# A change to a kernel

A Trainium2 kernel in Tile for eight cores. Each change is traced through the code before it is run; then its result is given, and at the end why.

## The inputs

From the reference program:

~~~python
kernel_name = 'mk_conv_seq_d1_conv_nhwc128_r2_d59a15'
~~~

The reference program's inputs, by name, type and shape, before any split over the cores:

~~~text
x: bfloat16 [32, 32, 32, 64]
L0_conv_ln1_g: bfloat16 [64]
L0_conv_ln1_b: bfloat16 [64]
L0_conv_qkv_w: bfloat16 [64, 192]
L0_conv_qkv_b: bfloat16 [192]
L0_conv_proj_w: bfloat16 [64, 64]
L0_conv_proj_b: bfloat16 [64]
L0_conv_rpb: bfloat16 [225, 4]
L0_conv_ln2_g: bfloat16 [64]
L0_conv_ln2_b: bfloat16 [64]
L0_conv_fc1_w: bfloat16 [64, 256]
L0_conv_fc1_b: bfloat16 [256]
L0_conv_fc2_w: bfloat16 [256, 64]
L0_conv_fc2_b: bfloat16 [64]
~~~

## The kernel

This version passes the check below.

~~~python
import functools
import ml_dtypes
import numpy as np
from concourse import bass, mybir
from concourse.libnrt import (
    PhysicalAddress,
    get_dma_mask_from_physical,
    logical_to_physical_core_id,
)
BF = mybir.dt.bfloat16
F32 = mybir.dt.float32
I32 = mybir.dt.int32
AF = mybir.ActivationFunctionType
ALU = mybir.AluOpType
AX = mybir.AxisListType
ENG = mybir.EngineType
ORDER = """
bn0a DVE; bn0b DVE; c0 DVE; pw0 ACT; wg POOL; W S 1 1; pq PE 0; xn0 DVE; bn1b DVE; qb ACT; pt PE 1; tr0 PE 2;
bn1a DVE; tab ACT; pc PE 3; wqk ACT; pv_ PE 0; tabm POOL; c1 DVE; pw1 ACT; xt0 DVE; W S 1 3; k0 PE 1;
xn1 DVE; bv ACT; q0 PE 2; wv ACT; v0 PE 0; ke0 ACT; ve0 ACT; bn2b DVE; W S 1 1; tr1 PE 3; bn2a DVE; xt1 DVE;
m00 ACT; c2 DVE; W S 1 1; pb PE 1; q1 PE 0; bfin ACT; m01 DVE; k1 PE 3; pw2 ACT; xn2 DVE; v1 PE 1; qe1 ACT;
ke1 ACT; s01 PE 0; bn3b DVE; m11 POOL; ve1 ACT; m10 DVE; tr2 PE 2; xt2 DVE; e01 ACT; s00 PE 1; xb0 POOL;
k2 PE 0; bn3a DVE; c3 DVE; q2 PE 3; s10 PE 0; e00 ACT; ke2 DVE; pw3 POOL; v2 PE 1; qe2 DVE; e10 ACT;
pv0 PE 2 0; m20 DVE; m21 DVE; rz0 DVE; s11 PE 1; xn3 POOL; ve2 ACT; s21 PE 0; on0 DVE; e11 ACT; tr3 PE 3;
xb1 POOL; xt3 DVE; ot0 PE 1; pv1 PE 0 2; e21 ACT; w1g POOL; k3 PE 3; oc0 ACT; s20 PE 1; rz1 DVE; on1 DVE;
ke3 ACT; xb2 POOL; q3 PE 1; p1 PE 3; e20 ACT; qe3 DVE; xb3 POOL; ot1 PE 0; rs0 PE 2; m31 DVE; w1c ACT;
pv2 PE 1 3; m30 POOL; oc1 ACT; b20b DVE; rs1 PE 0; b20a DVE; d0 DVE; px0 POOL; s30 PE 0; rz2 DVE; b21a DVE;
s31 PE 1; b21b DVE; d1 DVE; e30 ACT; on2 DVE; xh0 DVE; e31 ACT; v3 PE 1; ot2 PE 3; tt0 PE 2; TBL ACT;
px1 POOL; oc2 DVE; ht0 DVE; rs2 PE 3; xh1 DVE; f101 PE 0; f100 PE 1; b22a DVE; ve3 ACT; tt1 PE 2; b22b DVE;
pv3 PE 0 1; g010 ACT; d2 DVE; ht1 DVE; px2 POOL; g011 ACT; rz3 DVE; rf00 PE 2; g000 ACT; f110 PE 0; fl DVE;
f2000 PE; g001 ACT; f2010 PE; on3 DVE; f111 PE 1; g10 ACT; fi00 DVE; xh2 DVE; flp PE 0; rf1 PE 1; ot3 PE 2;
g11 ACT; flc DVE; oc3 DVE; f210 PE; tt2 PE 3; ht2 ACT; f211 PE; rs3 PE 0; IF IF; fi1 DVE; b23a DVE;
f120 PE 0; b23b DVE; g20 ACT; f121 PE 1; d3 DVE; rf01 PE 2; n30 DVE; n31 DVE; f2001 PE; f2011 PE; g21 ACT;
n32 DVE; n33 DVE; n34 DVE; n35 DVE; rf2 PE 3; n36 DVE; f220 PE; fi01 DVE; xh3 DVE; f221 PE; tt3 PE 2;
fi2 DVE; ht3 DVE; rf30 PE 3; f130 PE 0; g300 ACT; f131 PE 1; rf31 PE 2; g310 ACT; f2300 PE; f2310 PE;
g301 ACT; f2301 PE; fi30 DVE; g311 ACT; f2311 PE; fi31 DVE
""".replace("\n", " ").split(";")
EPS = 1e-5
NEG = -1.0e9
def input_shard_spec():
    return {"x": (("core_a", "core_b", "hbm"), None, None, None)}
def _consts():
    ident = np.eye(128, dtype=np.float32)
    fwd = np.zeros((128, 128), np.float32)
    for cp in range(2):
        for s in range(2):
            for v in range(4):
                for r in range(8):
                    h = (8 * v + r + 4) % 32
                    fwd[(cp * 2 + s) * 32 + h, ((v * 2 + s) * 2 + cp) * 8 + r] = 1.0
    pa = np.zeros((128, 128), np.float32)
    pb = np.zeros((128, 128), np.float32)
    for u in range(2):
        for c in range(8):
            for r in range(8):
                row = u * 64 + c * 8 + r
                col = ((c % 4) * 2 + c // 4) * 2 + u
                pa[row, col * 8 + r] = 1.0
                hi = 0 if r >= 4 else 1
                pb[row, (hi * 16 + col) * 4 + r % 4] = 1.0
    dup = np.zeros((128, 128), np.float32)
    for j in range(2):
        for k in range(64):
            dup[64 * j + k, k] = dup[64 * j + k, 64 + k] = 1.0
    cen = np.zeros((128, 128), np.float32)
    for u in range(2):
        cen[64 * u:64 * u + 64, 64 * u:64 * u + 64] = np.eye(64) - 1.0 / 64
    sel = np.zeros((128, 8, 8, 8), np.float32)
    for rq in range(8):
        for c in range(8):
            for r in range(8):
                sel[(7 - c) * 15 + rq + 7 - r, rq, c, r] = 1.0
    qm = np.zeros((128, 2), np.float32)
    s = (np.arange(128) // 16) % 2
    qm[:, 0] = s == 0
    qm[:, 1] = s == 1
    mk = np.zeros((2, 8, 8, 2, 2, 8, 8), np.float32)
    i = np.arange(8) >= 4
    dif = i[:, None] != i[None, :]
    for cm in range(2):
        for rm in range(2):
            cd = dif[None, :, None, :, None] & bool(cm)
            rd = dif[None, None, :, None, :] & bool(rm)
            mk[:, :, :, cm, rm] = np.where(cd | rd, NEG, 0.0)
    return [("cen", cen), ("fwd", fwd), ("qm", qm), ("dup", dup), ("mk", mk.reshape(128, 256)),
            ("sel", sel.reshape(128, 512)), ("pa", pa), ("pb", pb), ("ident", ident)]
def kernel(tc, ins, outs):
    nc = tc.nc
    PE, DVE, ACT, POOL, SP = nc.tensor, nc.vector, nc.scalar, nc.gpsimd, nc.sync
    x = ins["x"]
    out = outs[0]
    def dram(name):
        return ins["L0_conv_" + name]
    def vec(name, pattern):
        a = dram(name)
        a = a[:, :] if len(a.shape) == 2 else a[:]
        return bass.AP(a.tensor, a.offset, pattern)
    def before(first, second):
        tc.add_manual_dep(second.ins, first.ins.name,
                          mybir.DependencyInfo(mybir.DependencyClass.NoSync, mybir.DependencyReason.DATA),
                          reason="engine order")
    with (
        tc.sbuf_pool(name="cst", bufs=1) as cst,
        tc.psum_pool(name="ps", bufs=1) as psS,
        tc.psum_pool(name="pa", bufs=1) as psA,
    ):
        parts = _consts()
        blob = np.concatenate([p for _, p in parts], axis=1).astype(ml_dtypes.bfloat16)
        cdram = nc.inline_tensor(blob, name="cdram")
        groups = [("cen", "fwd", "qm"), ("dup", "mk", "sel"), ("pa", "pb", "ident")]
        C, cdma, o = {}, [], 0
        for g in groups:
            n = sum(p.shape[1] for nm, p in parts if nm in g)
            t = cst.tile([128, n], BF, name="k_" + g[0])
            cdma.append((t, o, n))
            k = 0
            for nm, p in parts:
                if nm in g:
                    C[nm] = t[:, k:k + p.shape[1]]
                    k += p.shape[1]
            o += n
        def load_const(eng, i):
            t, o_, n_ = cdma[i]
            eng.dma_start(out=t[:], in_=cdram[:, o_:o_ + n_])
        zz = cst.tile([128, 512], BF, name="zz")
        DVE.memset(zz[:], 0.0)
        ACT.preload_act_table_set("natural_log_exp_and_others")
        xs = [cst.tile([128, 2, 4, 64], BF, name=f"xs{n}") for n in range(4)]
        xp = [cst.tile([128, 2, 4, 64], BF, name=f"xp{n}") for n in range(4)]
        qkvw = cst.tile([128, 192], BF, name="qkvw")
        colb = cst.tile([128, 4], BF, name="colb")
        rows = cst.tile([1, 512], BF, name="rows")
        T0 = cst.tile([120, 32], BF, name="T0")
        wpb = cst.tile([128, 2, 64], BF, name="wpb")
        w1 = cst.tile([128, 256], BF, name="w1")
        w2 = cst.tile([128, 2, 64], BF, name="w2")
        b2c = cst.tile([128, 64], BF, name="b2c")
        ones = cst.tile([1, 128], BF, name="ones")
        DVE.memset(ones[:], 1.0)
        eps64 = cst.tile([128, 1], F32, name="eps64")
        DVE.memset(eps64[:], 64 * EPS)
        oneb = cst.tile([128, 1], BF, name="oneb")
        DVE.memset(oneb[:], 1.0)
        mhalf = cst.tile([128, 1], F32, name="mhalf")
        DVE.memset(mhalf[:], -0.5)
        wqk = cst.tile([128, 2, 2, 2, 32], BF, name="wqk")
        DVE.memset(wqk[:], 0.0)
        wv = cst.tile([128, 2, 64], BF, name="wv")
        DVE.memset(wv[:], 0.0)
        POOL.memset(wpb[:], 0.0)
        vt = [cst.tile([128, 4, 2, 4, 17], BF, name=f"vt{n}") for n in range(4)]
        def load_xs(eng, n, cp, s):
            w0 = (8 * n + 4 + 4 * cp) % 32
            eng.dma_start(out=xs[n][64 * cp + 32 * s:64 * cp + 32 * s + 32].rearrange("p u c k -> p u (c k)"),
                          in_=x[2 * s:2 * s + 2, :, w0:w0 + 4, :].rearrange("u h w c -> h u (w c)"))
        def load_xp(eng, n, cp):
            w0 = (8 * n + 4 + 4 * cp) % 32
            eng.dma_start(out=xp[n][64 * cp:64 * cp + 64].rearrange("p s c k -> p s (c k)"),
                          in_=x[:, :, w0:w0 + 4, :].rearrange("(s u) h w c -> (u h) s (w c)", s=2))
        for cp in range(2):
            for s in range(2):
                load_xs(SP, 0, cp, s)
        POOL.dma_start(out=colb[:, 0:1], in_=vec("ln1_g", [[0, 2], [1, 64], [1, 1]]))
        POOL.dma_start(out=colb[:, 1:2], in_=vec("ln1_b", [[0, 2], [1, 64], [1, 1]]))
        POOL.dma_start(out=rows[0:1, 0:192], in_=vec("qkv_b", [[192, 1], [1, 192]]))
        POOL.dma_start(out=T0[:], in_=vec("rpb", [[4, 8], [60, 15], [1, 32]]))
        SP.dma_start(out=qkvw[:], in_=vec("qkv_w", [[0, 2], [192, 64], [1, 192]]))
        load_const(SP, 0)
        load_const(SP, 1)
        for n in (1, 2):
            for cp in range(2):
                for s in range(2):
                    load_xs(SP, n, cp, s)
        load_const(SP, 2)
        for s in range(2):
            SP.dma_start(out=wpb[64 * s:64 * s + 64, s, :], in_=dram("proj_w")[:, :])
        SP.dma_start(out=rows[0:1, 192:256], in_=vec("proj_b", [[64, 1], [1, 64]]))
        for cp in range(2):
            for s in range(2):
                load_xs(SP, 3, cp, s)
        for cp in range(2):
            load_xp(SP, 0, cp)
        SP.dma_start(out=w1[:], in_=vec("fc1_w", [[0, 2], [256, 64], [1, 256]]))
        SP.dma_start(out=colb[:, 2:3], in_=vec("ln2_g", [[0, 2], [1, 64], [1, 1]]))
        SP.dma_start(out=colb[:, 3:4], in_=vec("ln2_b", [[0, 2], [1, 64], [1, 1]]))
        SP.dma_start(out=rows[0:1, 256:512], in_=vec("fc1_b", [[256, 1], [1, 256]]))
        for n in (1, 2):
            for cp in range(2):
                load_xp(SP, n, cp)
        SP.dma_start(out=w2[:], in_=dram("fc2_w")[:, :].rearrange("(t f) c -> f t c", t=2))
        SP.dma_start(out=b2c[:], in_=vec("fc2_b", [[0, 128], [1, 64]]))
        for cp in range(2):
            load_xp(SP, 3, cp)
        for n in range(4):
            POOL.memset(vt[n][:, :, :, :, 16:17], 1.0)
        def warm(n):
            pw = psS.tile([128, 2, 512], F32, name="pw", tag="S0")
            for _ in range(n):
                PE.matmul(pw[:, 0], lhsT=zz[:, 0:128], rhs=zz[:], start=True, stop=True)
        R = {}
        def tA(slot, shape, dt, nm):
            return psA.tile(shape, dt, name=nm, tag=f"A{slot}")
        def tS(slot, shape, dt, nm):
            return psS.tile(shape, dt, name=nm, tag=f"S{slot}")
        names = [step.split() for step in ORDER]
        pos = {w[0]: i for i, w in enumerate(names) if w[0] != "W"}
        reader = {"rs": "xh", "tt": "ht", "ot": "oc", "rf": "fi"}
        busy = {"A": set(), "S": set()}
        live = set()
        after = [w[0] for w in names[pos["IF"]:]]
        for w in names[:pos["IF"]]:
            key, last = w[0], None
            if key[:2] in reader and key[2:].isdigit():
                last = reader[key[:2]] + key[2:]
            elif key[:2] == "f1":
                last = "g" + key[2:]
            if last and any(k.startswith(last) for k in after):
                busy["S" if key[:2] == "f1" else "A"].add(int(w[2]))
                live.add(key)
        freeA = min(set(range(4)) - busy["A"])
        freeS = min(set(range(2)) - busy["S"])
        replaying = [False]
        def own(key, kind, sl, shape, dt, nm):
            if replaying[0] and key in live:
                return R[key]
            sl = (freeS if kind == "S" else freeA) if replaying[0] else sl[0]
            R[key] = (tS if kind == "S" else tA)(sl, shape, dt, nm)
            return R[key]
        colf = cst.tile([128, 4], F32, name="colf")
        qm = cst.tile([128, 2], F32, name="qm")
        qb = cst.tile([128, 1], F32, name="qb")
        qm4 = cst.tile([128, 2], F32, name="qm4")
        qbm = cst.tile([128, 2], F32, name="qbm")
        DIRECT = (0,)
        nt = [cst.tile([128, 8], F32, name=f"nt{i}") for i in range(2)]
        tab = cst.tile([128, 2, 2, 2, 64], BF, name="tab")
        wg = cst.tile([128, 192], BF, name="wg")
        bfin = cst.tile([128, 64], BF, name="bfin")
        w1g = cst.tile([128, 256], BF, name="w1g")
        w1c = cst.tile([128, 256], BF, name="w1c")
        b1c = cst.tile([128, 2], F32, name="b1c")
        bv = cst.tile([64, 1], BF, name="bv")
        rzall = cst.tile([128, 4, 2, 16], F32, name="rzall")
        def per_unit(shape, nm, dt=BF):
            return [cst.tile(shape, dt, name=f"{nm}{n}") for n in range(4)]
        XTs = per_unit([128, 16, 4, 8], "XT")
        OTs = per_unit([128, 16, 32], "OT")
        xns = per_unit([128, 4, 2, 64], "xn")
        Qts = per_unit([128, 2, 512], "Qt")
        Qfs = per_unit([128, 512], "Qf")
        Kts = per_unit([128, 512], "Kt")
        PTs = per_unit([128, 2, 2, 4, 2, 64], "PT")
        Ons = per_unit([128, 4, 2, 4, 16], "On")
        xb = per_unit([128, 2, 4, 64], "xb")
        xhs = per_unit([128, 4, 2, 64], "xh")
        HTs = per_unit([128, 4, 128], "HT")
        Gs = per_unit([128, 2, 2, 4, 128], "G")
        fins = per_unit([128, 2, 4, 64], "fin")
        sts = [per_unit([128, 4, 6], f"st{k}", F32) for k in range(2)]
        small = [[per_unit([128, 8], f"sm{k}{i}", F32) for i in range(3)] for k in range(2)]
        def s_wg(e, sl):
            POOL.tensor_copy(out=colf[:, 0:1], in_=colb[:, 0:1])
            POOL.tensor_tensor(out=wg[:], in0=qkvw[:], in1=colf[:, 0:1].broadcast_to([128, 192]), op=ALU.mult)
            POOL.tensor_copy(out=qm[:], in_=C["qm"])
            POOL.tensor_scalar(out=qm4[:], in0=qm[:], scalar1=0.25, scalar2=None, op0=ALU.mult)
        def s_pc(e, sl):
            R["pc"] = tA(sl[0], [128, 512], F32, "pc")
            PE.matmul(R["pc"][:, 0:192], lhsT=C["cen"], rhs=wg[:], start=True, stop=True)
        def s_wqk(e, sl):
            for u in range(2):
                us = slice(64 * u, 64 * u + 64)
                ACT.mul(wqk[us, :, :, u, :], R["pc"][us, 0:128].rearrange("p (k j c) -> p k j c", k=2, j=2), 8.0)
        def s_wv(e, sl):
            for u in range(2):
                us = slice(64 * u, 64 * u + 64)
                ACT.mul(wv[us, u, :], R["pc"][us, 128:192], 8.0)
        def s_pq(e, sl):
            pq = R["pq"] = tA(sl[0], [128, 512], F32, "pq")
            for j in range(2):
                for u in range(2):
                    o_ = slice(64 * j + 32 * u, 64 * j + 32 * u + 32)
                    PE.matmul(pq[o_, 0:1], lhsT=qkvw[0:64, 32 * j:32 * j + 32], rhs=colb[0:64, 1:2],
                              start=True, stop=False)
                    PE.matmul(pq[o_, 0:1], lhsT=rows[0:1, 32 * j:32 * j + 32], rhs=ones[0:1, 0:1],
                              start=False, stop=True)
        def s_qb(e, sl):
            ACT.mul(qb[:], R["pq"][:, 0:1], 0.25)
            for h2 in range(2):
                ACT.mul(qbm[:, h2:h2 + 1], R["pq"][:, 0:1], qm4[:, h2:h2 + 1])
        def s_pt(e, sl):
            pt = R["pt"] = tA(sl[0], [128, 8, 32], F32, "pt")
            for rq in range(8):
                for u in range(2):
                    PE.matmul(pt[64 * u:64 * u + 64, rq, :], lhsT=C["sel"][0:120, 64 * rq:64 * rq + 64],
                              rhs=T0[:], start=True, stop=True)
        def s_tab(e, sl):
            for j in range(2):
                ACT.copy(tab[64 * j:64 * j + 64, 0, 0].rearrange("p h (c r) -> p h c r", c=8),
                         R["pt"][64 * j:64 * j + 64].rearrange("p r (c h) -> p h c r", h=4)[:, 2 * j:2 * j + 2])
        def s_tabm(e, sl):
            for cm, rm in ((0, 1), (1, 0), (1, 1)):
                POOL.tensor_tensor(
                    out=tab[:, cm, rm], in0=tab[:, 0, 0],
                    in1=C["mk"][:, (cm * 2 + rm) * 64:(cm * 2 + rm + 1) * 64].unsqueeze(1).broadcast_to([128, 2, 64]),
                    op=ALU.add,
                )
        def s_pv_(e, sl):
            p = R["pv_"] = tA(sl[0], [128, 512], F32, "pv_")
            PE.matmul(p[0:64, 0:1], lhsT=qkvw[0:64, 128:192], rhs=colb[0:64, 1:2], start=True, stop=False)
            PE.matmul(p[0:64, 0:1], lhsT=rows[0:1, 128:192], rhs=ones[0:1, 0:1], start=False, stop=True)
        def s_bv(e, sl):
            ACT.copy(bv[:], R["pv_"][0:64, 0:1])
        def s_pb(e, sl):
            p = R["pb"] = tA(sl[0], [128, 512], F32, "pb")
            PE.matmul(p[:, 0:64], lhsT=bv[:].broadcast_to([64, 128]), rhs=wpb[0:64, 0, :], start=True, stop=False)
            PE.matmul(p[:, 0:64], lhsT=ones[:], rhs=rows[0:1, 192:256], start=False, stop=True)
        def s_bfin(e, sl):
            ACT.copy(bfin[:], R["pb"][:, 0:64])
        def s_w1g(e, sl):
            POOL.tensor_copy(out=colf[:, 2:3], in_=colb[:, 2:3])
            POOL.tensor_tensor(out=w1g[:], in0=w1[:], in1=colf[:, 2:3].broadcast_to([128, 256]), op=ALU.mult)
        def s_p1(e, sl):
            p1 = R["p1"] = tA(sl[0], [128, 512], F32, "p1")
            PE.matmul(p1[:, 0:256], lhsT=C["cen"], rhs=w1g[:], start=True, stop=True)
            for t in range(2):
                PE.matmul(p1[:, 256 + t:257 + t], lhsT=w1[0:64, 128 * t:128 * t + 128], rhs=colb[0:64, 3:4],
                          start=True, stop=False)
                PE.matmul(p1[:, 256 + t:257 + t], lhsT=rows[0:1, 256 + 128 * t:384 + 128 * t], rhs=ones[0:1, 0:1],
                          start=False, stop=True)
        def s_w1c(e, sl):
            ACT.mul(w1c[:], R["p1"][:, 0:256], 8.0)
            ACT.copy(b1c[:], R["p1"][:, 256:258])
        def m2(st):
            return st[:].rearrange("p c (g t) -> p c g t", t=3)[:, :, :, 2]
        def rstd(e, st, sm):
            vv, lg, rs = sm
            if e == "ACT":
                ACT.activation(lg[:].rearrange("p (c g) -> p c g", g=2), m2(st), AF.Ln, bias=eps64[:])
                ACT.activation(rs[:], lg[:], AF.Exp, scale=-0.5)
            else:
                POOL.tensor_tensor(out=rs[:], in0=vv[:], in1=mhalf[:].broadcast_to([128, 8]), op=ALU.pow)
        def addeps(st, sm):
            DVE.tensor_scalar(out=sm[0][:].rearrange("p (c g) -> p c g", g=2), in0=m2(st), scalar1=64 * EPS,
                              scalar2=None, op0=ALU.add)
        def sm_of(k, n):
            return [small[k][i][n] for i in range(3)]
        def copy(e, out_, in_):
            if e == "DVE":
                DVE.tensor_copy(out=out_.bitcast(I32), in_=in_.bitcast(I32))
            else:
                ACT.copy(out_, in_)
        def u_bn(n, half, e, sl):
            for c in range(2 * half, 2 * half + 2):
                DVE.bn_stats(out=sts[0][n][:, c, :], in_=xs[n][:, :, c, :].rearrange("p u k -> p k u"))
        def u_xn(n, e, sl):
            eng = POOL if e == "POOL" else DVE
            eng.tensor_tensor(out=xns[n][:].rearrange("p c u k -> p u c k"), in0=xs[n][:],
                              in1=small[0][2][n][:].rearrange("p (c u) -> p u c", u=2).unsqueeze(3)
                              .broadcast_to([128, 2, 4, 64]), op=ALU.mult)
        def u_tr(n, e, sl):
            p = R["tr", n] = tA(sl[0], [128, 4, 128], BF, "ptr")
            for c in range(4):
                PE.transpose(p[:, c, :], xns[n][:, c].rearrange("p a k -> p (a k)"), C["fwd"])
        def u_xt(n, e, sl):
            copy(e, XTs[n][:], R["tr", n][:].rearrange("q c (w r) -> q w c r", r=8))
        def qkmm(n, k, e, sl):
            p = R["qk"[k], n] = tA(sl[0], [128, 512], F32, "pqk")
            PE.matmul(p[:], lhsT=wqk[:, k].rearrange("p a b c -> p (a b c)"),
                      rhs=XTs[n][:].rearrange("q w c r -> q (w c r)"), start=True, stop=True)
        def u_qe(n, e, sl):
            if e == "ACT":
                ACT.activation(Qfs[n][:], R["q", n][:], AF.Identity, bias=qb[:], scale=0.25)
            else:
                DVE.tensor_scalar(out=Qfs[n][:], in0=R["q", n][:], scalar1=0.25, scalar2=qb[:], op0=ALU.mult,
                                  op1=ALU.add)
        def u_m(n, h2, e, sl):
            if n in DIRECT:
                if e == "ACT":
                    ACT.activation(Qts[n][:, h2, :], R["q", n][:], AF.Identity, bias=qbm[:, h2:h2 + 1],
                                   scale=qm4[:, h2:h2 + 1])
                else:
                    DVE.tensor_scalar(out=Qts[n][:, h2, :], in0=R["q", n][:], scalar1=qm4[:, h2:h2 + 1],
                                      scalar2=qbm[:, h2:h2 + 1], op0=ALU.mult, op1=ALU.add)
            elif e == "DVE":
                DVE.tensor_scalar(out=Qts[n][:, h2, :], in0=Qfs[n][:], scalar1=qm[:, h2:h2 + 1], scalar2=None,
                                  op0=ALU.mult)
            else:
                POOL.tensor_tensor(out=Qts[n][:, h2, :], in0=Qfs[n][:], in1=qm[:, h2:h2 + 1].broadcast_to([128, 512]),
                                   op=ALU.mult)
        def u_ke(n, e, sl):
            if e == "ACT":
                ACT.copy(Kts[n][:], R["k", n][:])
            else:
                DVE.tensor_copy(out=Kts[n][:], in_=R["k", n][:])
        def u_v(n, e, sl):
            p = R["v", n] = tA(sl[0], [128, 4, 2, 64], F32, "pV")
            for v in range(4):
                PE.matmul(p[:, v].rearrange("p u k -> p (u k)"),
                          lhsT=XTs[n][:, 4 * v:4 * v + 4].rearrange("q w c r -> q (w c r)"),
                          rhs=wv[:].rearrange("p u k -> p (u k)"), start=True, stop=True)
        def u_ve(n, e, sl):
            o_ = vt[n][:, :, :, :, 0:16].rearrange("p v u h d -> p (v u) h d")
            i_ = R["v", n][:].rearrange("p v u (h d) -> p (v u) h d", h=4)
            if e == "ACT":
                ACT.copy(o_, i_)
            else:
                DVE.tensor_copy(out=o_, in_=i_)
        def u_s(n, u, e, sl):
            cm = 1 if n == 3 else 0
            S = R["s", n, u] = tS(sl[0], [128, 2, 4, 128], F32, "S")
            for rm, vs in ((0, slice(0, 3)), (1, slice(3, 4))):
                for j in range(2):
                    js = slice(64 * j, 64 * j + 64)
                    nv = 3 if rm == 0 else 1
                    PE.matmul(S[:, j, vs, :], lhsT=C["dup"][js, :],
                              rhs=tab[js, cm, rm].rearrange("p h q -> p (h q)").unsqueeze(1)
                              .broadcast_to([64, nv, 128]),
                              start=(rm == 0), stop=False)
            for v in range(4):
                for s in range(2):
                    for j in range(2):
                        r0 = 64 * j + 32 * u
                        wsl = slice((2 * v + s) * 64, (2 * v + s) * 64 + 64)
                        PE.matmul(S[64 * s:64 * s + 64, j, v, :], lhsT=Kts[n][r0:r0 + 32, wsl],
                                  rhs=Qts[n][r0:r0 + 32, :, wsl], start=False, stop=(v == 3))
        def u_e(n, u, e, sl):
            ACT.activation(PTs[n][:, u].rearrange("p j v h q -> p (j v h q)"),
                           R["s", n, u][:].rearrange("p j v k -> p (j v k)"), AF.Exp)
        def u_pv(n, e, sl):
            if replaying[0]:
                t = tS(freeS, [128, 2, 512], F32, "Oslow")
                O = R["o", n] = [t[:, s, 0:272].rearrange("p (v h d) -> p v h d", v=4, h=4) for s in range(2)]
            else:
                O = R["o", n] = [tA(sl[s], [128, 4, 4, 17], F32, f"O{s}")[:] for s in range(2)]
            for v in range(4):
                for h in range(4):
                    for u in range(2):
                        for s in range(2):
                            ss = slice(64 * s, 64 * s + 64)
                            PE.matmul(O[s][64 * u:64 * u + 64, v, h, :], lhsT=PTs[n][ss, u, h // 2, v, h % 2, :],
                                      rhs=vt[n][ss, v, u, h, :], start=True, stop=True)
        def u_rz(n, e, sl):
            for s in range(2):
                DVE.reciprocal(out=rzall[:, n, s].rearrange("p (v h) -> p v h", v=4).unsqueeze(3),
                               in_=R["o", n][s][:, :, :, 16:17])
        def u_on(n, e, sl):
            O = R["o", n]
            rz = [rzall[:, n, s].rearrange("p (v h) -> p v h", v=4).unsqueeze(3) for s in range(2)]
            for s in range(2):
                DVE.tensor_tensor(out=Ons[n][:, :, s], in0=O[s][:, :, :, 0:16],
                                  in1=rz[s].broadcast_to([128, 4, 4, 16]), op=ALU.mult)
        def u_ot(n, e, sl):
            pO = own(f"ot{n}", "A", sl, [128, 16, 32], BF, "pO")
            for v in range(4):
                src = Ons[n][:, v].rearrange("p s h d -> p (s h d)")
                if v < 3:
                    PE.transpose(pO[:, :, 8 * v + 4:8 * v + 12], src, C["pa"])
                else:
                    dst = pO[:]
                    dst = bass.AP(dst.tensor, dst.offset, [list(dst.ap[0]), [28, 2], [32, 16], [1, 4]])
                    PE.transpose(dst, src, C["pb"])
        def u_oc(n, e, sl):
            copy(e, OTs[n][:], R[f"ot{n}"][:])
        def u_xb(n, e, sl):
            POOL.tensor_tensor(out=xb[n][:].rearrange("p s c k -> p (s c) k"),
                               in0=xp[n][:].rearrange("p s c k -> p (s c) k"),
                               in1=bfin[:].unsqueeze(1).broadcast_to([128, 8, 64]), op=ALU.add)
        def half(s):
            return slice(0, 2) if s is None else slice(s, s + 1)
        def resid(n, close, sl, nm, s=None):
            m = 2 if s is None else 1
            pp = own(nm, "A", sl, [128, m, 4, 64], F32, "pp")
            PE.matmul(pp[:].rearrange("p s c k -> p (s c k)"), lhsT=C["ident"],
                      rhs=xb[n][:, half(s)].rearrange("p s c k -> p (s c k)"), start=True, stop=False)
            for c in range(4):
                PE.matmul(pp[:, :, c, :], lhsT=OTs[n][:, 4 * c:4 * c + 4].rearrange("q a h -> q (a h)"),
                          rhs=wpb[:, half(s)].rearrange("p s k -> p (s k)"), start=False, stop=close and c == 3)
        def newton(n, k, e, sl):
            va, ya, yb = (small[1][i][n] for i in range(3))
            t0, t1 = nt
            if k == 0:
                DVE.tensor_scalar(out=ya[:].bitcast(I32), in0=va[:].bitcast(I32), scalar1=-0.5,
                                  scalar2=float(0x5F375A86), op0=ALU.mult, op1=ALU.add)
            else:
                y, yn = (ya, ya) if k < 4 else (ya, yb)
                if k % 3 == 1:
                    DVE.scalar_tensor_tensor(out=t0[:], in0=va[:], scalar=-0.5, in1=y[:], op0=ALU.mult, op1=ALU.mult)
                elif k % 3 == 2:
                    DVE.tensor_tensor(out=t1[:], in0=t0[:], in1=y[:], op=ALU.mult)
                else:
                    DVE.scalar_tensor_tensor(out=yn[:], in0=t1[:], scalar=1.5, in1=y[:], op0=ALU.add, op1=ALU.mult)
        def u_b2(n, half, e, sl):
            for c in range(2 * half, 2 * half + 2):
                DVE.bn_stats(out=sts[1][n][:, c, :], in_=R[f"rs{n}"][:, :, c, :].rearrange("p s k -> p k s"))
        def u_xh(n, e, sl):
            DVE.tensor_tensor(out=xhs[n][:].rearrange("p c s k -> p s c k"), in0=R[f"rs{n}"][:],
                              in1=small[1][2][n][:].rearrange("p (c s) -> p s c", s=2).unsqueeze(3)
                              .broadcast_to([128, 2, 4, 64]), op=ALU.mult)
        def u_tt(n, e, sl):
            p = own(f"tt{n}", "A", sl, [128, 4, 128], BF, "ptr2")
            for c in range(4):
                PE.transpose(p[:, c, :], xhs[n][:, c].rearrange("p u k -> p (u k)"), C["ident"])
        def u_ht(n, e, sl):
            copy(e, HTs[n][:], R[f"tt{n}"][:])
        def u_f1(n, t, e, sl):
            pg = own(f"f1{n}{t}", "S", sl, [128, 2, 512], F32, "pg")
            for s in range(2):
                ss = slice(64 * s, 64 * s + 64)
                PE.matmul(pg[:, s], lhsT=w1c[ss, 128 * t:128 * t + 128],
                          rhs=HTs[n][ss].rearrange("p c k -> p (c k)"), start=True, stop=True)
        def u_g(n, t, e, sl, s=None):
            ACT.activation(Gs[n][:, t, half(s)].rearrange("p s c k -> p (s c k)"),
                           R[f"f1{n}{t}"][:, half(s)].rearrange("p s k -> p (s k)"), AF.Gelu_apprx_tanh,
                           bias=b1c[:, t:t + 1])
        def u_f2(n, t, e, sl, s=None):
            ks = (0, 1) if s is None else (s,)
            rf = R[f"rf{n}" if s is None else f"rf{n}{s}"]
            for c in range(4):
                for i, k in enumerate(ks):
                    PE.matmul(rf[:, i, c, :], lhsT=Gs[n][:, t, k, c, :], rhs=w2[:, t, :], start=False,
                              stop=(c == 3 and k == ks[-1] and t == 1))
        def u_fi(n, e, sl, s=None):
            m = 8 if s is None else 4
            rf = R[f"rf{n}" if s is None else f"rf{n}{s}"]
            DVE.tensor_tensor(out=fins[n][:, half(s)].rearrange("p s c k -> p (s c) k"),
                              in0=rf[:].rearrange("p s c k -> p (s c) k"),
                              in1=b2c[:].unsqueeze(1).broadcast_to([128, m, 64]), op=ALU.add)
        def s_TBL(e, sl):
            ACT.preload_act_table_set("gelu_apprx_tanh_and_others")
        fl = {nm: cst.tile(sh, dt, name="fl_" + nm) for nm, sh, dt in
              (("a", [128, 128], F32), ("b", [128, 128], BF), ("c", [128, 1], BF), ("i", [1, 1], I32))}
        def s_fl(e, sl):
            f = rzall[:].rearrange("p a b c -> p (a b c)")
            DVE.tensor_scalar(out=fl["a"][:], in0=f, scalar1=1e-20, scalar2=None, op0=ALU.is_ge)
            DVE.scalar_tensor_tensor(out=fl["b"][:], in0=f, scalar=1e20, in1=fl["a"][:], op0=ALU.is_le, op1=ALU.mult,
                                     accum_out=fl["c"][:])
        def s_flp(e, sl):
            p = R["flp"] = tA(sl[0], [1, 1], F32, "pf")
            PE.matmul(p[:], lhsT=oneb[:], rhs=fl["c"][:], start=True, stop=True)
        def s_flc(e, sl):
            DVE.tensor_copy(out=fl["i"][:], in_=R["flp"][:])
        def slow_table():
            tabT = cst.tile([128, 2, 2, 2, 128], BF, name="tabT")
            p = tA(freeA, [128, 8, 128], BF, "pT")
            for i in range(8):
                for j in range(2):
                    PE.transpose(p[64 * j:64 * j + 64, i, :], tab[:, i // 4, i // 2 % 2, i % 2, :], C["ident"])
            DVE.tensor_copy(out=tabT[:].rearrange("p a b c k -> p (a b c) k"), in_=p[:])
            return tabT
        slow = {nm: cst.tile(sh, dt, name="slow_" + nm) for nm, sh, dt in
                (("m", [128, 8], F32), ("d", [128, 8, 64], F32), ("P", [128, 8, 64], BF))}
        def slow_softmax(n, u, j, tabT):
            cm = 1 if n == 3 else 0
            r0 = 64 * j + 32 * u
            js = slice(64 * j, 64 * j + 64)
            S = tA(freeA, [128, 4, 2, 64], F32, "Sq")
            for rm, vs in ((0, slice(0, 3)), (1, slice(3, 4))):
                nv = 3 if rm == 0 else 1
                PE.matmul(S[:, vs], lhsT=C["dup"][js, :],
                          rhs=tabT[js, cm, rm, :, js].unsqueeze(1).broadcast_to([64, nv, 2, 64]),
                          start=(rm == 0), stop=False)
            for v in range(4):
                for s in range(2):
                    wsl = slice((2 * v + s) * 64, (2 * v + s) * 64 + 64)
                    for h2 in range(2):
                        PE.matmul(S[64 * s:64 * s + 64, v, h2, :], lhsT=Qts[n][r0:r0 + 32, h2, wsl],
                                  rhs=Kts[n][r0:r0 + 32, wsl], start=False, stop=(v == 3 and h2 == 1))
            Sv = S[:].rearrange("p v h k -> p (v h) k")
            DVE.tensor_reduce(out=slow["m"][:], in_=Sv, op=ALU.max, axis=AX.X)
            DVE.tensor_tensor(out=slow["d"][:], in0=Sv, in1=slow["m"][:].unsqueeze(2).broadcast_to([128, 8, 64]),
                              op=ALU.subtract)
            ACT.activation(slow["P"][:], slow["d"][:], AF.Exp)
            p = tA(freeA, [128, 8, 128], BF, "pT")
            for i in range(8):
                for s in range(2):
                    PE.transpose(p[64 * s:64 * s + 64, i, :], slow["P"][:, i, :], C["ident"])
            for s in range(2):
                ss = slice(64 * s, 64 * s + 64)
                DVE.tensor_copy(out=PTs[n][ss, u, j].rearrange("p v h q -> p (v h) q"), in_=p[ss, :, ss])
        def s_W(e, sl):
            pw = tA(sl[0], [128, 512], F32, "pw") if e == "A" else tS(sl[0], [128, 2, 512], F32, "pw")[:, 0]
            for _ in range(sl[1]):
                PE.matmul(pw[:, :] if e == "A" else pw, lhsT=zz[:, 0:128], rhs=zz[:], start=True, stop=True)
        def safe_path():
            replaying[0] = True
            tabT = slow_table()
            for n in range(4):
                for u in range(2):
                    for j in range(2):
                        slow_softmax(n, u, j, tabT)
                redo(n, ("pv", "rz", "on", "ot", "oc", "rs", "b2", "d", "px", "n3", "xh", "tt", "ht"))
            ACT.preload_act_table_set("gelu_apprx_tanh_and_others")
            for n in range(4):
                redo(n, ("f1", "g", "rf", "f2", "fi"))
            replaying[0] = False
        def finish():
            for nm, e, *sl in names[pos["IF"] + 1:]:
                F[nm](e, [int(k) for k in sl])
        def redo(n, kinds):
            for nm, e, *sl in names[:pos["IF"]]:
                if any(nm[:len(k)] == k and nm[len(k):len(k) + 1] == str(n) or nm[:2] == k == f"n{n}" for k in kinds):
                    F[nm](e, [int(k) for k in sl])
        F = {}
        for nm in ("wg", "pc", "wqk", "wv", "pq", "qb", "pt", "tab", "tabm", "pv_", "bv", "pb", "bfin", "w1g", "p1",
                   "w1c", "TBL", "W", "fl", "flp", "flc"):
            F[nm] = locals()["s_" + nm]
        part = functools.partial
        for n in range(4):
            for nm in ("xn", "tr", "xt", "qe", "ke", "v", "ve", "pv", "rz", "on", "ot", "oc", "xb", "xh", "tt", "ht", "fi"):
                F[f"{nm}{n}"] = part(locals()["u_" + nm], n)
            for nm in ("m", "s", "e", "f1", "g", "f2"):
                for k in range(2):
                    F[f"{nm}{n}{k}"] = part(locals()["u_" + nm], n, k)
            for s in range(2):
                F[f"fi{n}{s}"] = part(u_fi, n, s=s)
                F[f"rf{n}{s}"] = part(lambda n_, s_, e, sl: resid(n_, False, sl, f"rf{n_}{s_}", s_), n, s)
                for t in range(2):
                    F[f"g{n}{t}{s}"] = part(u_g, n, t, s=s)
                    F[f"f2{n}{t}{s}"] = part(u_f2, n, t, s=s)
            for k in range(2):
                F[f"bn{n}{'ab'[k]}"] = part(u_bn, n, k)
                F[f"b2{n}{'ab'[k]}"] = part(u_b2, n, k)
            F[f"q{n}"] = part(qkmm, n, 0)
            F[f"k{n}"] = part(qkmm, n, 1)
            F[f"c{n}"] = part(lambda n_, e, sl: addeps(sts[0][n_], sm_of(0, n_)), n)
            F[f"d{n}"] = part(lambda n_, e, sl: addeps(sts[1][n_], sm_of(1, n_)), n)
            F[f"pw{n}"] = part(lambda n_, e, sl: rstd(e, sts[0][n_], sm_of(0, n_)), n)
            for k in range(7):
                F[f"n{n}{k}"] = part(newton, n, k)
            F[f"px{n}"] = part(lambda n_, e, sl: rstd(e, sts[1][n_], sm_of(1, n_)), n)
            F[f"rs{n}"] = part(lambda n_, e, sl: resid(n_, True, sl, f"rs{n_}"), n)
            F[f"rf{n}"] = part(lambda n_, e, sl: resid(n_, False, sl, f"rf{n_}"), n)
        with tc.manual_schedule(engines={ENG.PE, ENG.DVE, ENG.Activation, ENG.Pool}):
            warm(9)
            for nm, e, *sl in names[:pos["IF"]]:
                F[nm](e, [int(k) for k in sl])
            rv = nc.values_load(fl["i"][0:1, 0:1], engines={ENG.PE, ENG.DVE, ENG.Activation, ENG.Pool},
                                min_val=0, max_val=16384)
            with tc.If(rv < 16384, preferred_fallthrough_block=False) as cmp:
                saved = dict(R)
                safe_path()
                finish()
                R.clear()
                R.update(saved)
            with cmp.Else():
                finish()
        pieces = [(int(w[0][2]), int(w[0][3]) if w[0][3:] else None) for w in names if w[0][:2] == "fi"]
        units = list(dict.fromkeys(n for n, _ in pieces))
        rbufs = [cst.tile([128, 8, 256 if s is not None else 512], BF, name=f"rbuf{i}")
                 for i, (_, s) in enumerate(pieces)]
        def store(src, b0, n, s):
            m = src.shape[1]
            src = src.rearrange("p r (s k) -> p r s k", k=256)
            for cp in range(2):
                w0 = (8 * n + 4 * cp + 4) % 32
                dst = out[:, :, w0:w0 + 4, :].rearrange("(r s u) h w c -> (u h) r s (w c)", u=2, s=2)
                SP.dma_start(out=dst[:, b0:b0 + m, half(s)].rearrange("p r s k -> p (r s) k") if s is None
                             else dst[:, b0:b0 + m, s],
                             in_=src[64 * cp:64 * cp + 64].rearrange("p r s k -> p (r s) k"))
        def fin(n, s=None):
            return fins[n][:, half(s)].rearrange("p s c k -> p (s c k)")
        with tc.collective(replica_groups=[list(range(8))], shared_outs=[r[:] for r in rbufs],
                           sems=len(pieces)) as cc:
            for arm in tc.SwitchCoreId([ENG.Pool, ENG.SP], n=128):
                me = int(arm) % 128
                lg = arm.logical
                rank = lg % 8
                root = logical_to_physical_core_id(lg - rank, arm.node_id_4)
                if rank == 0:
                    cc.wait_entry_barrier(synchronizes=[r[:] for r in rbufs])
                    tot = 0
                    for r in range(1, 8):
                        src = logical_to_physical_core_id(lg - rank + r, arm.node_id_4)
                        tot += bin(get_dma_mask_from_physical(src, root)).count("1")
                    store(fin(units[0]).unsqueeze(1), 0, units[0], None)
                    for i, (n, s) in enumerate(pieces):
                        if n == units[-1] and s != 1:
                            store(fin(n).unsqueeze(1), 0, n, None)
                        cc.wait_inc(cc.sems[i], tot, acquire=[rbufs[i][:]])
                        store(rbufs[i][:, 1:8, :], 1, n, s)
                        if n in units[1:-1] and s != 0:
                            store(fin(n).unsqueeze(1), 0, n, None)
                else:
                    pa = PhysicalAddress.from_phys(root, node_id=arm.node_id_4)
                    for i, (n, s) in enumerate(pieces):
                        cc.remote_dma(rbufs[i][:, rank, :], fin(n, s),
                                      remote_sem=cc.sems[i], pid=pa.pnc, routing_id=pa.rid,
                                      dma_engine_mask=get_dma_mask_from_physical(me, root))
~~~

## The check

Each version is built for the chip and then run in the instruction-level simulator with its race detector on. The run must end, and the outputs must be finite and agree with the reference within bounds. A version can fail by a data race, a semaphore race, a deadlock, NaN or inf, wrong values, a read of memory that it has not written, or a refusal by the build. The simulator fills memory that was never written with NaN and refuses most reads of bytes that still belong to an earlier tile. Tile gives a tile its slot at its first write; tiles of one tag take their slots in the order in which the code first writes them, while other ready work may be reordered; a deadlock over slots is found when the kernel is built.

## Change 1, to the kernel above

~~~diff
--- before.py
+++ after.py
@@ -15,25 +15,25 @@
 AX = mybir.AxisListType
 ENG = mybir.EngineType
 ORDER = """
-bn0a DVE; bn0b DVE; c0 DVE; pw0 ACT; wg POOL; W S 1 1; pq PE 0; xn0 DVE; bn1b DVE; qb ACT; pt PE 1; tr0 PE 2;
-bn1a DVE; tab ACT; pc PE 3; wqk ACT; pv_ PE 0; tabm POOL; c1 DVE; pw1 ACT; xt0 DVE; W S 1 3; k0 PE 1;
-xn1 DVE; bv ACT; q0 PE 2; wv ACT; v0 PE 0; ke0 ACT; ve0 ACT; bn2b DVE; W S 1 1; tr1 PE 3; bn2a DVE; xt1 DVE;
-m00 ACT; c2 DVE; W S 1 1; pb PE 1; q1 PE 0; bfin ACT; m01 DVE; k1 PE 3; pw2 ACT; xn2 DVE; v1 PE 1; qe1 ACT;
-ke1 ACT; s01 PE 0; bn3b DVE; m11 POOL; ve1 ACT; m10 DVE; tr2 PE 2; xt2 DVE; e01 ACT; s00 PE 1; xb0 POOL;
-k2 PE 0; bn3a DVE; c3 DVE; q2 PE 3; s10 PE 0; e00 ACT; ke2 DVE; pw3 POOL; v2 PE 1; qe2 DVE; e10 ACT;
-pv0 PE 2 0; m20 DVE; m21 DVE; rz0 DVE; s11 PE 1; xn3 POOL; ve2 ACT; s21 PE 0; on0 DVE; e11 ACT; tr3 PE 3;
-xb1 POOL; xt3 DVE; ot0 PE 1; pv1 PE 0 2; e21 ACT; w1g POOL; k3 PE 3; oc0 ACT; s20 PE 1; rz1 DVE; on1 DVE;
-ke3 ACT; xb2 POOL; q3 PE 1; p1 PE 3; e20 ACT; qe3 DVE; xb3 POOL; ot1 PE 0; rs0 PE 2; m31 DVE; w1c ACT;
-pv2 PE 1 3; m30 POOL; oc1 ACT; b20b DVE; rs1 PE 0; b20a DVE; d0 DVE; px0 POOL; s30 PE 0; rz2 DVE; b21a DVE;
-s31 PE 1; b21b DVE; d1 DVE; e30 ACT; on2 DVE; xh0 DVE; e31 ACT; v3 PE 1; ot2 PE 3; tt0 PE 2; TBL ACT;
-px1 POOL; oc2 DVE; ht0 DVE; rs2 PE 3; xh1 DVE; f101 PE 0; f100 PE 1; b22a DVE; ve3 ACT; tt1 PE 2; b22b DVE;
-pv3 PE 0 1; g010 ACT; d2 DVE; ht1 DVE; px2 POOL; g011 ACT; rz3 DVE; rf00 PE 2; g000 ACT; f110 PE 0; fl DVE;
-f2000 PE; g001 ACT; f2010 PE; on3 DVE; f111 PE 1; g10 ACT; fi00 DVE; xh2 DVE; flp PE 0; rf1 PE 1; ot3 PE 2;
-g11 ACT; flc DVE; oc3 DVE; f210 PE; tt2 PE 3; ht2 ACT; f211 PE; rs3 PE 0; IF IF; fi1 DVE; b23a DVE;
-f120 PE 0; b23b DVE; g20 ACT; f121 PE 1; d3 DVE; rf01 PE 2; n30 DVE; n31 DVE; f2001 PE; f2011 PE; g21 ACT;
-n32 DVE; n33 DVE; n34 DVE; n35 DVE; rf2 PE 3; n36 DVE; f220 PE; fi01 DVE; xh3 DVE; f221 PE; tt3 PE 2;
-fi2 DVE; ht3 DVE; rf30 PE 3; f130 PE 0; g300 ACT; f131 PE 1; rf31 PE 2; g310 ACT; f2300 PE; f2310 PE;
-g301 ACT; f2301 PE; fi30 DVE; g311 ACT; f2311 PE; fi31 DVE
+bn0b DVE; bn0a DVE; c0 DVE; pw0 ACT; wg POOL; xn0 DVE; W S 1 1; pv_ PE 0; bv ACT; pq PE 1; pt PE 2; bn1b DVE;
+qb ACT; tab ACT; pc PE 3; bn1a DVE; tr0 PE 0; c1 DVE; tabm POOL; wv ACT; pw1 ACT; xt0 DVE; xn1 DVE; W S 1 3;
+v0 PE 1; wqk ACT; ve0 ACT; W S 1 1; k0 PE 2; bn2a DVE; q0 PE 3; ke0 ACT; bn2b DVE; tr1 PE 0; xt1 DVE;
+m00 ACT; c2 DVE; W S 1 1; pb PE 1; bfin ACT; v1 PE 2; pw2 ACT; m01 DVE; q1 PE 0; xn2 DVE; k1 PE 1; ve1 ACT;
+ke1 ACT; s01 PE 0; bn3b DVE; tr2 PE 3; bn3a DVE; qe1 ACT; xt2 DVE; s00 PE 1; e01 ACT; m11 DVE; xb0 POOL;
+c3 DVE; v2 PE 2; e00 ACT; q2 PE 1; m10 DVE; ve2 DVE; k2 PE 0; pw3 POOL; s11 PE 0; ke2 DVE; qe2 ACT;
+pv0 PE 3 2; m21 DVE; e11 ACT; m20 DVE; s10 PE 1; xn3 POOL; rz0 DVE; on0 DVE; s20 PE 0; e10 ACT; tr3 PE 0;
+xb1 POOL; xt3 DVE; ot0 PE 1; pv1 PE 2 3; e20 ACT; xb2 POOL; q3 PE 0; rz1 DVE; oc0 ACT; qe3 ACT; s21 PE 1;
+on1 DVE; xb3 POOL; k3 PE 1; v3 PE 0; e21 ACT; ke3 DVE; ot1 PE 2; rs0 PE 3; ve3 ACT; m31 POOL; oc1 DVE;
+pv2 PE 1 2; xr0 ACT; m30 DVE; b20a DVE; s31 PE 0; w1g POOL; b20b DVE; d0 DVE; rz2 DVE; px0 ACT; rs1 PE 0;
+xc0 POOL; e31 ACT; on2 DVE; b21b DVE; s30 PE 1; xr1 ACT; xh0 DVE; ot2 PE 1; e30 ACT; oc2 DVE; xc1 POOL;
+p1 PE 2; tt0 PE 3; b21a DVE; w1c ACT; ht0 DVE; rs2 PE 1; d1 DVE; pv3 PE 2 3; TBL ACT; b22a DVE; px1 POOL;
+f101 PE 0; b22b DVE; rz3 DVE; d2 DVE; g010 ACT; f100 PE 1; on3 DVE; g000 ACT; px2 POOL; ot3 PE 2; xh1 DVE;
+xr2 ACT; oc3 DVE; f2000 PE 3; tt1 PE 0; g011 ACT; f2010 PE; rs3 PE 2; fl DVE; ht1 DVE; xc2 POOL; g001 ACT;
+flp PE 0; fi00 DVE; f110 PE 0; b23a DVE; xr3 ACT; flc DVE; g10 ACT; f111 PE 1; b23b DVE; f2001 PE 3; xh2 DVE;
+xc3 POOL; f2011 PE; d3 DVE; g11 ACT; IF IF; n30 DVE; fi01 DVE; tt2 PE 0; n31 DVE; f210 PE 1; ht2 DVE;
+f211 PE; n32 DVE; f120 PE 0; n33 DVE; n34 DVE; n35 DVE; n36 DVE; g20 ACT; f121 PE 1; fi1 DVE; xh3 DVE;
+g21 ACT; W A 0 5; tt3 PE 0; f220 PE 1; ht3 DVE; f221 PE; f130 PE 0; f131 PE 1; fi2 DVE; g30 ACT; g31 ACT;
+W A 0 4; f230 PE 0; f231 PE; fi3 DVE
 """.replace("\n", " ").split(";")
 EPS = 1e-5
 NEG = -1.0e9
@@ -214,6 +214,8 @@
                 last = reader[key[:2]] + key[2:]
             elif key[:2] == "f1":
                 last = "g" + key[2:]
+            elif key[:2] == "f2" and len(w) > 2:
+                key, last = "rf" + key[2] + key[4:], "fi" + key[2] + key[4:]
             if last and any(k.startswith(last) for k in after):
                 busy["S" if key[:2] == "f1" else "A"].add(int(w[2]))
                 live.add(key)
@@ -231,7 +233,8 @@
         qb = cst.tile([128, 1], F32, name="qb")
         qm4 = cst.tile([128, 2], F32, name="qm4")
         qbm = cst.tile([128, 2], F32, name="qbm")
-        DIRECT = (0,)
+        DIRECT = tuple(n for n in range(4) if f"qe{n}" not in pos)
+        COPY = tuple(n for n in range(4) if f"xr{n}" in pos)
         nt = [cst.tile([128, 8], F32, name=f"nt{i}") for i in range(2)]
         tab = cst.tile([128, 2, 2, 2, 64], BF, name="tab")
         wg = cst.tile([128, 192], BF, name="wg")
@@ -252,6 +255,8 @@
         PTs = per_unit([128, 2, 2, 4, 2, 64], "PT")
         Ons = per_unit([128, 4, 2, 4, 16], "On")
         xb = per_unit([128, 2, 4, 64], "xb")
+        xr = per_unit([128, 2, 4, 64], "xr")
+        xrb = per_unit([128, 2, 4, 64], "xrb")
         xhs = per_unit([128, 4, 2, 64], "xh")
         HTs = per_unit([128, 4, 128], "HT")
         Gs = per_unit([128, 2, 2, 4, 128], "G")
@@ -512,19 +517,31 @@
             ACT.activation(Gs[n][:, t, half(s)].rearrange("p s c k -> p (s c k)"),
                            R[f"f1{n}{t}"][:, half(s)].rearrange("p s k -> p (s k)"), AF.Gelu_apprx_tanh,
                            bias=b1c[:, t:t + 1])
+        def u_xr(n, e, sl):
+            copy(e, xr[n][:].rearrange("p s c k -> p (s c k)"), R[f"rs{n}"][:].rearrange("p s c k -> p (s c k)"))
+        def u_xc(n, e, sl):
+            POOL.tensor_tensor(out=xrb[n][:].rearrange("p s c k -> p (s c) k"),
+                               in0=xr[n][:].rearrange("p s c k -> p (s c) k"),
+                               in1=b2c[:].unsqueeze(1).broadcast_to([128, 8, 64]), op=ALU.add)
         def u_f2(n, t, e, sl, s=None):
             ks = (0, 1) if s is None else (s,)
-            rf = R[f"rf{n}" if s is None else f"rf{n}{s}"]
+            key = f"rf{n}" if s is None else f"rf{n}{s}"
+            first = n in COPY and t == 0
+            if first:
+                own(key, "A", sl, [128, len(ks), 4, 64], F32, "pf2")
             for c in range(4):
                 for i, k in enumerate(ks):
-                    PE.matmul(rf[:, i, c, :], lhsT=Gs[n][:, t, k, c, :], rhs=w2[:, t, :], start=False,
-                              stop=(c == 3 and k == ks[-1] and t == 1))
+                    PE.matmul(R[key][:, i, c, :], lhsT=Gs[n][:, t, k, c, :], rhs=w2[:, t, :],
+                              start=first and c == 0 and i == 0, stop=(c == 3 and k == ks[-1] and t == 1))
         def u_fi(n, e, sl, s=None):
             m = 8 if s is None else 4
             rf = R[f"rf{n}" if s is None else f"rf{n}{s}"]
+            if n in COPY:
+                add = xrb[n][:, half(s)].rearrange("p s c k -> p (s c) k")
+            else:
+                add = b2c[:].unsqueeze(1).broadcast_to([128, m, 64])
             DVE.tensor_tensor(out=fins[n][:, half(s)].rearrange("p s c k -> p (s c) k"),
-                              in0=rf[:].rearrange("p s c k -> p (s c) k"),
-                              in1=b2c[:].unsqueeze(1).broadcast_to([128, m, 64]), op=ALU.add)
+                              in0=rf[:].rearrange("p s c k -> p (s c) k"), in1=add, op=ALU.add)
         def s_TBL(e, sl):
             ACT.preload_act_table_set("gelu_apprx_tanh_and_others")
         fl = {nm: cst.tile(sh, dt, name="fl_" + nm) for nm, sh, dt in
@@ -588,7 +605,7 @@
                 for u in range(2):
                     for j in range(2):
                         slow_softmax(n, u, j, tabT)
-                redo(n, ("pv", "rz", "on", "ot", "oc", "rs", "b2", "d", "px", "n3", "xh", "tt", "ht"))
+                redo(n, ("pv", "rz", "on", "ot", "oc", "rs", "xr", "xc", "b2", "d", "px", "n3", "xh", "tt", "ht"))
             ACT.preload_act_table_set("gelu_apprx_tanh_and_others")
             for n in range(4):
                 redo(n, ("f1", "g", "rf", "f2", "fi"))
@@ -606,7 +623,7 @@
             F[nm] = locals()["s_" + nm]
         part = functools.partial
         for n in range(4):
-            for nm in ("xn", "tr", "xt", "qe", "ke", "v", "ve", "pv", "rz", "on", "ot", "oc", "xb", "xh", "tt", "ht", "fi"):
+            for nm in ("xn", "tr", "xt", "qe", "ke", "v", "ve", "pv", "rz", "on", "ot", "oc", "xb", "xr", "xc", "xh", "tt", "ht", "fi"):
                 F[f"{nm}{n}"] = part(locals()["u_" + nm], n)
             for nm in ("m", "s", "e", "f1", "g", "f2"):
                 for k in range(2):
~~~

### Trace

**Step 1. The hunks in order.**
- ORDER: new engine order for PE, DVE, ACT and Pool, new A and S slots, new steps `xr*`, `xc*` and `W A 0 n`. The `rf*` steps are gone, and unit 3 is no longer split.
- The `busy`/`live` scan gets a branch for `f2` steps that carry a slot.
- `DIRECT` and `COPY` are derived from `pos`.
- Eight new SBUF tiles `xr`, `xrb`, 1 KiB per partition each.
- `u_xr`, `u_xc`, `u_f2`, `u_fi`: the residual is copied out of PSUM, `b2c` is added on Pool, and `f2` opens its own PSUM tile.
- `redo` gets `xr`, `xc`; the table `F` gets both names.

**Step 2. Order, A slots on the main path.** Does any new tile on a slot come before the last reader of the old one?
- A0: `pv_`(bv), `tr0`(xt0), `tr1`(xt1), `q1`(qe1), `k2`(ke2), `tr3`(xt3), `q3`(qe3), `v3`(ve3), `rs1`(xr1, b21a, b21b, xh1), `tt1`(ht1), `flp`(flc), `tt2`(ht2), W, `tt3`(ht3), W, `f230`.
- A1: `pq`, `v0`, `pb`, `k1`, `q2`, `ot0`, `k3`, `pv2`, `ot2`, `rs2`(xr2, b22a, b22b, xh2), `f210`(fi1), `f220`.
- A2: `pt`, `k0`, `v1`, `v2`, `pv0`, `pv1`, `ot1`, `pv2`, `p1`, `pv3`, `ot3`, `rs3`(…, xh3).
- A3: `pc`(wv, wqk), `q0`(m00, m01), `tr2`, `pv0`, `pv1`, `rs0`, `tt0`, `pv3`, `f2000`(fi00), `f2001`(fi01).

Each last reader precedes the next writer in ORDER, so A slots close on the main path.

**Step 3. S slots on the main path.** S0: `s01`, `s11`, `s20`, `s31`, `f101`(g010, g011), `f110`(g10), `f120`, `f130`. S1: `s00`, `s10`, `s21`, `s30`, `f100`(g000, g001), `f111`, `f121`, `f131`. `g011` precedes `f110` and `g001` precedes `f111`, so these close too. Here `f101` and `f100` sit on different slots.

**Step 4. Data order on the main path.** `s11` reads both halves of `Qts[1]`; `m11` and `m10` precede it. `px0 ACT` reads `sts[1][0]` directly through Ln and Exp, before `TBL`; `px1` and `px2` on Pool follow `d1` and `d2`. `n30` follows `d3`. `xc0` follows `xr0`, and `fi00` follows `xc0`. `DIRECT` becomes (0,), since only `qe0` is missing. `COPY` is all four units.

**Step 5. `u_f2` accumulation.** Do matmuls with `start=False` on a fresh tile read stale data? Only c=0, i=0 of t=0 has `start=True`. As the Trainium skill's PSUM page states, that clears the written bits over the whole bank in the quadrants written. The output has 128 partitions, so all four are covered. The other t=0 matmuls therefore overwrite and t=1 adds. No other group opens in that bank in between. The values hold.

**Step 6. New operands.** `xr` is written by ACT from PSUM, which is legal. `xc` on Pool has only SBUF operands (`xr`, `b2c`, `xrb`), so it never touches PSUM. `u_fi` on DVE takes one PSUM input and one SBUF input.

**Step 7. Collective.** The pieces are (0,0), (0,1), (1,None), (2,None), (3,None). The root stores its own unit 3 once, since `s != 1` holds for None. Receive buffers are 2×4096 + 3×8192 = 32768 bytes, as with the old six pieces. Growth is 8 KiB from `xr` and `xrb`.

**Step 8. `busy` and `live`.** Before IF, `rs3` (reader `xh3` after IF) gives A2. `f2001 PE 3` maps to `rf01`, whose reader `fi01` comes after IF, giving A3. `f101`, `f100`, `f110`, `f111` map to `g01`, `g00`, `g10`, `g11`; after IF only `g20`, `g21`, `g30`, `g31` occur. So `busy["S"]` is empty, `freeS` = 0, `freeA` = 0, and no `f1` key is live.

**Step 9. `safe_path`, attention part.** For n=0 the replay gives `pv0` on S0, then `ot0`, `rs0`, `tt0` on A0. `xr0`, `b20a`, `b20b`, `xh0` all precede `tt0`. Unit 3 uses the live `rs3`. No cycle appears there.

**Step 10. `safe_path`, MLP part, n=0.** `redo(n, ("f1", "g", "rf", "f2", "fi"))` walks ORDER. What sequence results? From the printed lines: `f101`, `g010`, `f100`, `g000`, `f2000`, `g011`, `f2010`, `g001`, `fi00`, `f2001`, `f2011`.

`own` executes `sl = (freeS if kind == "S" else freeA) if replaying[0] else sl[0]`. Hence `f101` and `f100` both get tag S0, in a pool made with `bufs=1`. Two slots are no longer available, unlike in step 3.

**Step 11. Do those two tiles block each other?** `f100` is a new tile of tag S0, so its first write must await release of `f101`'s tile. That release needs both readers, `g010` and `g011`, because each reads one half of `R["f101"]`. ACT is in `tc.manual_schedule(engines=…)`, so its order is as written: `g010`, `g000`, `g011`, `g001`. `g000` reads `R["f100"]`.

The chain is: `f100` (PE) waits for `g011`; `g011` stands behind `g000` on ACT; `g000` waits for `f100`. That is a closed cycle.

**Step 12. Is the cycle new?** The old order has `f101`, `f100`, `g010`, `g011`, `g000`, `g001`. There `f100` also waits for `g011`, but `g010` and `g011` need only `f101` and run ahead of `g000` on ACT. PE waits and then continues. The swap of `g000` before `g011` closes the loop. Units 1 to 3 escape: unit 1 has `f110`, `g10`, `f111`, `g11`, and units 2 and 3 have no `f1` or `g` step before IF.

**Step 13. Can the untaken branch spare it?** The branch `rv < 16384` may never be taken at run time. However, both arms are traced and given slots when the kernel is built, and a slot deadlock is found there.

**Step 14. Weighing.** The main path, accumulation, operands and collective close. The replay arm contains a slot cycle on S0 between `f100`, `g000` and `g011`, independent of any schedule freedom as long as ACT keeps the written order. The forecast is a deadlock found at build.

Verdict before the run: it deadlocks (chance of passing: 7 in 100).

### Result

The version deadlocked.

~~~text
concourse.bass_interp.DeadlockException: Deadlock detected!
Tile pg_2157 (needed by I-2158, InstMatmult from kernel.py::514) is waiting for a slot of tag 'S0' of pool 'ps' (bufs=1); all of that tag's slots are held by pg_2153.
If the tiles on a line above must be live at the same time, raise bufs= for their tag or give some of them another tag.
Core 0, ins I-2159, InstMatmult from kernel.py::514 deadlocked waiting for instruction I-2158, InstMatmult from kernel.py::514 to start in instruction I-2159
Core 0, ins I-2160, InstActivation from kernel.py::517 deadlocked waiting for instruction I-2158, InstMatmult from kernel.py::514 to complete in instruction I-2160
Core 0, ins I-2160, InstActivation from kernel.py::517 deadlocked waiting for instruction I-2159, InstMatmult from kernel.py::514 to complete in instruction I-2160
Core 0, ins I-2162, InstMatmult from kernel.py::534 deadlocked waiting for instruction I-2160, InstActivation from kernel.py::517 to complete in instruction I-2162
Core 0, ins I-2162, InstMatmult from kernel.py::534 deadlocked waiting for instruction I-2159, InstMatmult from kernel.py::514 to start in instruction I-2162
Core 0, ins I-2163, InstMatmult from kernel.py::534 deadlocked waiting for instruction I-2160, InstActivation from kernel.py::517 to complete in instruction I-2163
Core 0, ins I-2163, InstMatmult from kernel.py::534 deadlocked waiting for instruction I-2162, InstMatmult from kernel.py::534 to start in instruction I-2163
Core 0, ins I-2164, InstMatmult from kernel.py::534 deadlocked waiting for instruction I-2163, InstMatmult from kernel.py::534 to start in instruction I-2164
Core 0, ins I-2164, InstMatmult from kernel.py::534 deadlocked waiting for instruction I-2162, Ins
~~~

## Trying a fix

Step 11 found this cycle: pg_2153 is f101's tile, pg_2157 f100's; I-2158 and I-2159 are f100's matmuls, I-2160 is g000, and I-2162 begins f2000. The message is cut afterwards. A repair needs both readers of f101 before g000; moving g011 suffices and keeps f2000's input written first.

~~~diff
--- before.py
+++ after.py
@@ -28,6 +28,6 @@
 xc0 POOL; e31 ACT; on2 DVE; b21b DVE; s30 PE 1; xr1 ACT; xh0 DVE; ot2 PE 1; e30 ACT; oc2 DVE; xc1 POOL;
 p1 PE 2; tt0 PE 3; b21a DVE; w1c ACT; ht0 DVE; rs2 PE 1; d1 DVE; pv3 PE 2 3; TBL ACT; b22a DVE; px1 POOL;
-f101 PE 0; b22b DVE; rz3 DVE; d2 DVE; g010 ACT; f100 PE 1; on3 DVE; g000 ACT; px2 POOL; ot3 PE 2; xh1 DVE;
-xr2 ACT; oc3 DVE; f2000 PE 3; tt1 PE 0; g011 ACT; f2010 PE; rs3 PE 2; fl DVE; ht1 DVE; xc2 POOL; g001 ACT;
+f101 PE 0; b22b DVE; rz3 DVE; d2 DVE; g010 ACT; g011 ACT; f100 PE 1; on3 DVE; g000 ACT; px2 POOL; ot3 PE 2; xh1 DVE;
+xr2 ACT; oc3 DVE; f2000 PE 3; tt1 PE 0; f2010 PE; rs3 PE 2; fl DVE; ht1 DVE; xc2 POOL; g001 ACT;
 flp PE 0; fi00 DVE; f110 PE 0; b23a DVE; xr3 ACT; flc DVE; g10 ACT; f111 PE 1; b23b DVE; f2001 PE 3; xh2 DVE;
 xc3 POOL; f2011 PE; d3 DVE; g11 ACT; IF IF; n30 DVE; fi01 DVE; tt2 PE 0; n31 DVE; f210 PE 1; ht2 DVE;
~~~

In replay, g010 and g011 need only f101, so they release S0 before f100; g000 then precedes f2000. The main path keeps its slots and data order. Replay units 1 to 3 also free A0 and S0 in order, and rf01 and rs3 keep their own slots. No storage is added. The remaining risks are a later fault hidden by the build failure and the extra bf16 roundings through xr and xrb. Chance of passing: 85 in 100.

The patched version passed the check.

The run confirms that with `g011` before `g000` the replay builds, and that both roundings through `xr` and `xrb` stay within bounds here; the patched version was not run on a chip. The patch cures the fault. "A repair needs both readers of f101 before g000" holds only while `f101` and `f100` share S0 and `f101` is written first. Given up: `xr2`, `g000` and `f2000` now stand behind `g011`. `redo` still inherits `ORDER`, where later edits could reopen the cycle.

## Why change 1 failed

The deciding rule is one slot per tag in a pool with `bufs=1`: the next tile's first write waits for every reader of the tile before it. It comes from the code and the message. The passing kernel shared the same replay slot and was protected by its order: `f101`, `f100`, `g010`, `g011`, `g000`, `g001`, with both readers of `f101` ahead of `g000` on ACT.

On a chip. The build stops while the instructions are being ordered, so no program exists and nothing reaches a chip.

The trace in hindsight. The forecast was right, and by the real cause. Step 10 decided it by writing out the replay sequence and slots; step 11 closed the loop through ACT's order. Step 3's lists leave out the warm-up tiles of `warm(9)` on S0 and of the `W S` steps on S1, which nothing reads. Recounted, the other slot entries in steps 2 and 3, `freeS` and `freeA` of 0, A2 and A3 in `busy`, the 32768 receive bytes and the 8 KiB growth agree with the code. The result bears out step 13: the replay arm is given slots at build. Step 12's claim that unit 1 escapes also holds: the patched version leaves `f110`, `g10`, `f111`, `g11` as they were and builds. The trace named no second fault, and the passing run showed none.

To carry over. When an order list is changed and a fallback path replays a filtered part of it onto fewer slots, write out the replayed sequence with the fallback's slots and check that every reader of one tile, and every step which that reader waits for, comes, on its own engine, before any step that needs the next tile of that tag.
